# A change to a kernel

A Trainium2 kernel in raw Bass. Each change is traced through the code before it is run; then its result is given, and at the end why.

## The inputs

From the reference program:

~~~python
kernel_name = 'mk_xattn_ffn_d2_seqx_r4_46dfd6'
~~~

The reference program's inputs, by name, type and shape:

~~~text
x: float32 [2, 1024, 256]
ctx_768: float32 [2, 77, 192]
L0_xattn_Wq: float32 [256, 1024]
L0_xattn_Wk: float32 [192, 1024]
L0_xattn_Wv: float32 [192, 1024]
L0_xattn_Wo: float32 [1024, 256]
L0_xattn_bo: float32 [256]
L0_xattn_q_down: float32 [256, 32]
L0_xattn_q_up: float32 [32, 1024]
L0_xattn_q_alpha: float32 [1]
L0_xattn_k_down: float32 [192, 32]
L0_xattn_k_up: float32 [32, 1024]
L0_xattn_k_alpha: float32 [1]
L0_xattn_v_down: float32 [192, 32]
L0_xattn_v_up: float32 [32, 1024]
L0_xattn_v_alpha: float32 [1]
L0_xattn_o_down: float32 [1024, 32]
L0_xattn_o_up: float32 [32, 256]
L0_xattn_o_alpha: float32 [1]
L0_xattn_Wk_ipa: float32 [192, 1024]
L0_xattn_Wv_ipa: float32 [192, 1024]
L0_ffn_Wr1: float32 [256, 64]
L0_ffn_br1: float32 [64]
L0_ffn_Wr2: float32 [64, 8]
L0_ffn_br2: float32 [8]
L0_ffn_Ws1: float32 [256, 1024]
L0_ffn_bs1: float32 [1024]
L0_ffn_Ws2: float32 [1024, 256]
L0_ffn_bs2: float32 [256]
L0_ffn_We1: float32 [8, 256, 1024]
L0_ffn_be1: float32 [8, 1024]
L0_ffn_We2: float32 [8, 1024, 256]
L0_ffn_be2: float32 [8, 256]
L1_xattn_Wq: float32 [256, 256]
L1_xattn_bq: float32 [256]
L1_xattn_Wk: float32 [256, 192]
L1_xattn_bk: float32 [256]
L1_xattn_Wv: float32 [256, 192]
L1_xattn_bv: float32 [256]
L1_xattn_Wo: float32 [256, 256]
L1_xattn_bo: float32 [256]
L1_ffn_router_w: float32 [256, 8]
L1_ffn_w_in: float32 [8, 256, 256]
L1_ffn_b_in: float32 [8, 256]
L1_ffn_w_out: float32 [8, 256, 256]
L1_ffn_b_out: float32 [8, 256]
~~~

## The kernel

This version passes the check below. Parts that the changes do not touch are left out, as marked.

~~~python
import math
from contextlib import ExitStack
import concourse.bass as bass
from concourse import mybir
FP = mybir.dt.float32
FR = mybir.dt.float32r
I32 = mybir.dt.int32
ALU = mybir.AluOpType
ACT = mybir.ActivationFunctionType
AX = mybir.AxisListType
P = 128
NB, SEQ, D = 2, 1024, 256
TOK = NB * SEQ
NT = TOK // P
DK = D // P
KEYS, IPA, DC = 77, 4, 192
CP, CK = 96, 2
RANK = 32
E, TOPK = 8, 2
TOKEN, GATE, ROW = D, D + 1, D + 2
ST = 256
# ... lines 22 to 27 left out
LOW = 32
SPLIT = LOW + 1
class Layer:
    def __init__(self, n, heads, dh, segments, lora, hid, shared, func):
        self.n, self.heads, self.dh, self.segments = n, heads, dh, segments
        self.lora, self.hid, self.shared, self.func = lora, hid, shared, func
        self.scale = dh ** -0.5
        self.by_head = len(segments) == 1
        self.hp = P // dh
        self.groups = heads // self.hp
        self.n_g = self.hp * KEYS
        self.cols = heads * KEYS
        self.chunks = -(-self.cols // P)
# ... lines 41 to 43 left out
        self.c0 = [g * self.n_g // P for g in range(self.groups)]
# ... lines 45 to 47 left out
        self.tiles = ROUTED + self.sh_tiles
LAYERS = [
# ... lines 50 to 54 left out
class Stage:
    def __init__(self, sync, tensor, gpsimd, vector, scalar, evacuated):
        self.sync, self.tensor, self.gpsimd, self.vector, self.scalar = sync, tensor, gpsimd, vector, scalar
        self.evacuated = evacuated
# ... lines 59 to 84 left out
def wait(eng, sem, value):
    if not isinstance(value, int) or value > 0:
        eng.wait_ge(sem, value)
# ... lines 88 to 99 left out
    def load(self, sp):
        sp.dma_start(self.g.X[:], self.x.rearrange("(t p) d -> p t d", p=P)).then_inc(self.s_x, 16)
    def zero_slots(self, sp):
        rows = self.g.xs.rearrange("(a p) d -> p a d", p=P)
        sp.wait_ge(self.s_zf, 3)
        for a in range(0, rows.shape[1], 2):
            sp.dma_start(rows[:, a:a + 2, :], self.g.zero[:]).then_inc(self.g.s_zeroed, 16)
        for acc in self.g.acc[1:]:
            rows = acc[0:TOK].rearrange("(a p) d -> p a d", p=P)
            for a in range(0, NT, 2):
                sp.dma_start(rows[:, a:a + 2, :], self.g.zero[:, :, 0:D]).then_inc(self.g.s_zeroed, 16)
    def constants(self, pool):
        g, gp = self.g, self.nc.gpsimd
        gp.memset(g.ident[:], 0.0).then_inc(self.s_c, 1)
        gp.memset(g.before[:], 1.0).then_inc(self.s_c, 1)
        gp.memset(g.ones[:], 1.0).then_inc(self.s_c, 1)
        pool.wait_ge(self.s_c, 3)
        gp.affine_select(out=g.ident[:], in_=g.ident[:], compare_op=ALU.not_equal, fill=1.0,
                         base=0, pattern=[[-1, P]], channel_multiplier=1).then_inc(self.s_c, 1)
        gp.affine_select(out=g.before[:], in_=g.before[:], compare_op=ALU.is_gt, fill=0.0,
                         base=0, pattern=[[1, P]], channel_multiplier=-1).then_inc(self.s_c, 1)
        gp.iota(g.iota_e[:], pattern=[[0, NT], [1, E]], base=0, channel_multiplier=0,
                allow_small_or_imprecise_dtypes=True).then_inc(self.s_c, 1)
        gp.iota(g.iota_thr[:], pattern=[[0, E], [P, TOK // P]], base=0, channel_multiplier=0,
                allow_small_or_imprecise_dtypes=True).then_inc(self.s_c, 1)
        gp.iota(g.iota_tile[:], pattern=[[1, ROUTED], [0, E]], base=0, channel_multiplier=0,
                allow_small_or_imprecise_dtypes=True).then_inc(self.s_c, 1)
        gp.memset(g.zero[:, :, 0:D], 0.0).then_inc(self.s_zf, 1)
        gp.memset(g.zero[:, :, GATE:ROW], 0.0).then_inc(self.s_zf, 1)
        gp.iota(g.zero[:, :, TOKEN:GATE], pattern=[[0, 2], [1, 1]], base=TOK, channel_multiplier=1,
                allow_small_or_imprecise_dtypes=True).then_inc(self.s_zf, 1)
    def ones(self, dve):
        dve.wait_ge(self.s_c, 8)
        self.nc.vector.tensor_copy(self.g.ones_r[:], self.g.ones[:]).then_inc(self.s_st, 1)
    def tile_statistics(self, dve, t):
        if t == 0:
            dve.wait_ge(self.s_x, 16)
        self.nc.vector.bn_stats(self.g.stats[:, t, :], self.g.X[:, t, :]).then_inc(self.s_st, 1)
    def statistics(self, dve):
        g, v = self.g, self.nc.vector
        dve.wait_ge(self.s_st, 1 + NT)
        for t in range(NT):
            last = v.bn_aggr(g.mv[:, t, :], g.stats[:, t, :])
        last.then_inc(self.s_st, 1)
        dve.wait_ge(self.s_st, 2 + NT)
# ... lines 145 to 147 left out
        self.s_v, self.s_q, self.s_r = sem(tag + "_var_eps"), sem(tag + "_sqrt"), sem(tag + "_chain")
    def act(self, act):
        act.wait_ge(self.s_v, 1)
        self.nc.scalar.activation(self.g.sq[:], self.g.ve[:], ACT.Sqrt).then_inc(self.s_q, 1)
    def dve(self, dve):
        g, v, s_r = self.g, self.nc.vector, self.s_r
        v.tensor_scalar(g.ve[:], g.mv[:, :, 1], EPS, None, ALU.add).then_inc(self.s_v, 1)
        dve.wait_ge(self.s_q, 1)
        v.reciprocal(g.rstd[:], g.sq[:]).then_inc(s_r, 1)
        dve.wait_ge(s_r, 1)
        v.tensor_tensor(g.sq[:], g.rstd[:], g.rstd[:], ALU.mult).then_inc(s_r, 1)
        dve.wait_ge(s_r, 2)
        v.tensor_tensor(g.sq[:], g.sq[:], g.ve[:], ALU.mult).then_inc(s_r, 1)
        dve.wait_ge(s_r, 3)
        v.tensor_scalar(g.sq[:], g.sq[:], -0.5, 1.5, ALU.mult, ALU.add).then_inc(s_r, 1)
        dve.wait_ge(s_r, 4)
        v.tensor_tensor(g.rstd[:], g.rstd[:], g.sq[:], ALU.mult).then_inc(s_r, 1)
        dve.wait_ge(s_r, 5)
def first_setup(nc, ctx, own, g, L, w, sem, prepare):
    T = f"as{L.n}_"
    deviation = InverseDeviation(nc, g, sem, T + "ln")
    s_c, s_w = sem(T + "context_loaded"), [sem(f"{T}wk_wv_loaded{i}") for i in range(2)]
    s_q, s_lq = sem(T + "wq_wo_loaded"), sem(T + "low_rank_loaded")
    s_mask, s_zero, s_al = sem(T + "context_masked"), sem(T + "zeroed"), sem(T + "alpha")
    s_lk, s_low = sem(T + "ctx_lora"), sem(T + "ctx_lora_copied")
    s_ch, s_cl = sem(T + "context_high"), sem(T + "context_low")
    s_wh, s_wl = sem(T + "wk_wv_high"), sem(T + "wk_wv_low")
    s_kv, s_bh, s_bl = sem(T + "kv"), sem(T + "block_diagonal_high"), sem(T + "block_diagonal_low")
    s_u, s_us, s_uh, s_ul = sem(T + "low_rank"), sem(T + "wq_wo_sum"), sem(T + "wq_wo_high"), sem(T + "wq_wo_low")
    s_a, s_ahi, s_alo = sem(T + "a"), sem(T + "a_high"), sem(T + "a_low")
    s_b, s_bhi, s_blo = sem(T + "b"), sem(T + "b_high"), sem(T + "b_low")
    G, n, hp, dh = L.groups, L.n_g, L.hp, L.dh
    HD = L.heads * dh
    NC = 2 * CK
    JB = NB * KEYS
    org = KEYS - IPA
    with ExitStack() as staged:
        raw = [staged.enter_context(nc.sbuf_tensor(T + name, [P, NC, HD], FP)) for name in ("wk", "wv")]
        rh, rl = (staged.enter_context(nc.sbuf_tensor(T + name, [P, 1, 2, NC, P], FR)) for name in ("wh0", "wl0"))
    g.Bh[L.n], g.Bl[L.n] = (own.enter_context(nc.sbuf_tensor(f"{name}{L.n}", [P, NB, L.chunks, D], FR)) for name in ("B_high", "B_low"))
    sb = lambda name, shape, dt=FP: ctx.enter_context(nc.sbuf_tensor(T + name, shape, dt))
    pb = lambda name, shape: ctx.enter_context(nc.psum_tensor(T + name, shape, FP))
    wh, wl = (rh, sb("wh1", [P, 1, 2, NC, P], FR)), (rl, sb("wl1", [P, 1, 2, NC, P], FR))
    c, ci = sb("ctx", [CP, CK, NB, KEYS]), sb("ctx_ipa", [CP, CK, NB, KEYS])
    ch, cl = sb("ctx_high", [P, 1 + NC, JB], FR), sb("ctx_low", [P, 1 + NC, JB], FR)
    low = sb("low", [P, 2, JB])
    wq, wo, bo = sb("wq", [P, G, D]), sb("wo", [P, G, D]), sb("bo", [1, D])
    qh, ql = sb("qh", [P, 2, D], FR), sb("ql", [P, 2, D], FR)
    oh, ol = sb("oh", [P, G, D], FR), sb("ol", [P, G, D], FR)
    kd, vd = sb("kd", [CP, CK, RANK]), sb("vd", [CP, CK, RANK])
    qu, qd, od, ou = sb("qu", [RANK, HD]), sb("qd", [RANK, D]), sb("od", [RANK, HD]), sb("ou", [RANK, D])
    al, head0 = sb("al", [RANK, 4]), sb("head0", [1, P])
    kh, kl = sb("kh", [P, 2, NB, n], FR), sb("kl", [P, 2, NB, n], FR)
    vh, vl = sb("vh", [P, NB, sum(L.win)], FR), sb("vl", [P, NB, sum(L.win)], FR)
    ps_kv = pb("ps_kv", [P, 2, 2, 256])
    ps_u = pb("ps_u", [P, 2, 512])
    ps_a = pb("ps_a", [P, 2, 512])
    ps_b = pb("ps_b", [P, 2, 2, D])
    Ah, Al, Bh, Bl = g.Ah[L.n], g.Al[L.n], g.Bh[L.n], g.Bl[L.n]
    base = [sum(L.win[:gi]) for gi in range(G)]
    off = [base[gi] + gi * n - P * L.c0[gi] for gi in range(G)]
    b_items = [(b, c0, min(2, L.chunks - c0)) for b in range(NB) for c0 in range(0, L.chunks, 2)]
# ... lines 210 to 213 left out
    keys = lambda gi: slice(gi * n, (gi + 1) * n)
    def diagonal(gi, ks, vs):
        for hh in range(hp):
            rows, at = slice(dh * hh, dh * (hh + 1)), hh * KEYS
            for i, dst in enumerate((ks[rows, gi % 2, :, at:at + KEYS], vs[rows, :, at + off[gi]:at + off[gi] + KEYS])):
                yield dst, ps_kv[rows, gi % 2, i, 0:JB].rearrange("p (b j) -> p b j", b=NB)
    def sync(sp):
        for dst, src in small:
            sp.dma_start(dst[:], src).then_inc(s_c, 16)
        for i, s in enumerate(s_w):
            half = slice(i * HD // 2, (i + 1) * HD // 2)
            for dst, src in zip(raw, (w["wk"], w["wv"])):
                sp.dma_start(dst[:, :, half], src[:, :, half]).then_inc(s, 16)
            if i == 0:
                for dst, src in ranks:
                    sp.dma_start(dst[:], src).then_inc(s_lq, 16)
                for dst, src in outer:
                    sp.dma_start(dst[:], src).then_inc(s_q, 16)
        prepare.load(sp)
        prepare.zero_slots(sp)
    def tensor(pe):
        def keys_values(gi):
            pe.wait_ge(s_wl, 2 * (gi + 1))
            wait(pe, s_bl, gi - 1)
            for i in range(2):
                for k in range(NC):
                    j = k + 1 if k else i
                    last = product(nc, ps_kv[:, gi % 2, i, 0:JB], (wh[gi % 2][:, 0, i, k, :], wl[gi % 2][:, 0, i, k, :]),
                                   (ch[:, j, :], cl[:, j, :]), k == 0, k == NC - 1)
            last.then_inc(s_kv, 1)
        pe.wait_ge(s_c, 16 * len(small))
        pe.wait_ge(s_mask, 3)
        for i, down in enumerate((kd, vd)):
# ... lines 247 to 252 left out
        for gi in range(G):
# ... lines 254 to 268 left out
        for i, (b, c0, nch) in enumerate(b_items):
            wait(pe, s_blo, i - 1)
            for k in range(c0, c0 + nch):
# ... lines 272 to 275 left out
                for gi in over:
                    v0 = base[gi] + (k - L.c0[gi]) * P
# ... lines 278 to 280 left out
    def gpsimd(pool):
        gp = nc.gpsimd
        for zeros in (kh, kl, vh, vl):
            gp.memset(zeros[:].bitcast(FP), 0.0).then_inc(s_zero, 1)
        prepare.constants(pool)
        first = L.segments[0][1]
        gp.memset(head0[:, 0:first], 1.0).then_inc(s_zero, 1)
        gp.memset(head0[:, first:], 0.0).then_inc(s_zero, 1)
        for gi in range(G):
# ... lines 290 to 293 left out
    def vector(dve):
        v = nc.vector
        for zeros in (ch, cl):
# ... lines 297 to 309 left out
        for j, src in ((0, c[:, 0]), (1, c[:, 0]), (2, c[:, 1])):
# ... lines 311 to 318 left out
        v.tensor_scalar(ou[:], ou[:], al[:, 3:4], None, ALU.mult).then_inc(s_al, 1)
# ... lines 320 to 322 left out
        tiles = 0
        for gi in range(G):
            for r, dst in enumerate((wq, wo)):
                dve.wait_ge(s_u, 2 * gi + r + 1)
                v.tensor_tensor(dst[:, gi, :], dst[:, gi, :], ps_u[:, r, 0:D], ALU.add).then_inc(s_us, 1)
            for r, (src, high, dst) in enumerate(((wq, qh[:, gi % 2], ql[:, gi % 2]), (wo, oh[:, gi], ol[:, gi]))):
                dve.wait_ge(s_uh, 2 * gi + r + 1)
                v.tensor_tensor(dst, src[:, gi, :], high, ALU.subtract).then_inc(s_ul, 1)
            if gi + 1 < G:
                low_diagonal(gi + 1)
            for k in range(DK):
                dve.wait_ge(s_ahi, DK * gi + k + 1)
                v.tensor_tensor(Al[:, :, k, keys(gi)], ps_a[:, k, 0:NB * n].rearrange("p (b j) -> p b j", b=NB),
                                Ah[:, :, k, keys(gi)], ALU.subtract).then_inc(s_alo, 1)
# ... lines 337 to 343 left out
        for i, (b, k, nch) in enumerate(b_items):
            dve.wait_ge(s_bhi, i + 1)
            v.tensor_tensor(Bl[:, b, k:k + nch, :], ps_b[:, i % 2, 0:nch, :], Bh[:, b, k:k + nch, :], ALU.subtract).then_inc(s_blo, 1)
    def scalar(act):
        a = nc.scalar
        def high_w(gi):
            if gi % (G // 2) == 0:
                act.wait_ge(s_w[gi // (G // 2)], 32)
            wait(act, s_kv, gi - 1)
            for i in range(2):
                a.copy(wh[gi % 2][:, 0, i], raw[i][:, :, cols(gi)]).then_inc(s_wh, 1)
        def high_diagonal(gi):
            act.wait_ge(s_kv, gi + 1)
            wait(act, s_a, DK * (gi - 1))
            if gi == 0:
                act.wait_ge(s_zero, 6)
            for dst, src in diagonal(gi, kh, vh):
                last = a.copy(dst, src)
            last.then_inc(s_bh, 1)
        act.wait_ge(s_mask, 3)
        for j, src in ((0, c[:, 0]), (1, c[:, 0]), (2, c[:, 1])):
            a.copy(ch[0:CP, j], src.rearrange("p b j -> p (b j)"))
        a.copy(ch[0:CP, 3:], ci[:].rearrange("p k b j -> p k (b j)")).then_inc(s_ch, 1)
        act.wait_ge(s_al, 1)
        for i in range(2):
            act.wait_ge(s_lk, i + 1)
            a.activation(low[CP:P, i], ps_u[0:RANK, i, 0:JB], ACT.Copy, scale=al[:, 1 + i:2 + i]).then_inc(s_low, 1)
            act.wait_ge(s_low, i + 1)
            a.copy(ch[CP:P, i], low[CP:P, i]).then_inc(s_ch, 1)
# ... lines 373 to 375 left out
        for gi in range(G):
            for r, (src, dst) in enumerate(((wq, qh[:, gi % 2]), (wo, oh[:, gi]))):
                act.wait_ge(s_us, 2 * gi + r + 1)
                if r == 0:
                    wait(act, s_a, DK * (gi - 1))
                a.copy(dst, src[:, gi, :]).then_inc(s_uh, 1)
            if gi + 2 < G:
                high_w(gi + 2)
            if gi + 1 < G:
                high_diagonal(gi + 1)
            for k in range(DK):
                act.wait_ge(s_a, DK * gi + k + 1)
                a.copy(Ah[:, :, k, keys(gi)], ps_a[:, k, 0:NB * n].rearrange("p (b j) -> p b j", b=NB)).then_inc(s_ahi, 1)
        deviation.act(act)
        for i, (b, k, nch) in enumerate(b_items):
# ... lines 391 to 438 stand in the diff
    ps_kv = pb("ps_kv", [P, 2, 2, 256])
# ... lines 440 to 645 stand in the diff
    s_s, s_mx, s_sub, s_exp = sem(T + "scores"), sem(T + "max"), sem(T + "shifted"), sem(T + "exp")
    s_sum, s_inv, s_pn = sem(T + "sum"), sem(T + "inverse"), sem(T + "probs")
    s_pt, s_phi, s_plo = sem(T + "probs_transposed"), sem(T + "probs_high"), sem(T + "probs_low")
    s_o, s_res, s_bn, s_pad, s_aggr = sem(T + "out"), sem(T + "residual"), sem(T + "bn"), sem(T + "pad"), sem(T + "aggr")
    H, NS, CH = L.heads, len(L.segments), L.chunks
    sb = lambda name, shape, dt=FP: ctx.enter_context(nc.sbuf_tensor(T + name, shape, dt))
    pb = lambda name, shape: ctx.enter_context(nc.psum_tensor(T + name, shape, FP))
    xn = sb("xn", [P, 2, D])
    xh, xl = sb("xh", [P, 2, DK, P], FR), sb("xl", [P, 2, DK, P], FR)
    sm = sb("sm", [P, L.cols])
    pr = sb("pr", [P, 2, L.pad])
    mx, su, inv = sb("mx", [P, H, NS]), sb("su", [P, H, NS]), sb("inv", [P, H, NS])
    ph, pl = sb("ph", [P, CH, P], FR), sb("pl", [P, CH, P], FR)
    ps_x = pb("ps_x", [P, 512])
    NS2 = 2 if L.by_head else 1
    ps_s = pb("ps_s", [P, NS2, 512 * (-(-L.cols // 512))])
    ps_p = pb("ps_p", [P, 512 * (-(-L.pad // 512))])
    ps_o = pb("ps_o", [P, 512])
    NK, HB = L.banks, H // L.banks
    banked = [ps_s[:, i].rearrange("p (b x) -> p b x", b=NK)[:, :, 0:L.cols // NK] for i in range(NS2)]
    scores_of = [a.rearrange("p b (h j) -> p b h j", j=KEYS) for a in banked]
    shifted = sm[:, :].rearrange("p (b h j) -> p b h j", b=NK, j=KEYS)
    maxima = mx[:].rearrange("p (b h) s -> p b h s", b=NK)
    probs_t = ps_p[:, 0:L.pad].rearrange("p (c t) -> p c t", t=P)
    Ah, Al, Bh, Bl = g.Ah[L.n], g.Al[L.n], g.Bh[L.n], g.Bl[L.n]
    parts = (slice(0, 4), slice(4, CH))
    def steps(eng, body, cuts):
        for lo, hi in cuts:
# ... lines 674 to 676 left out
            else:
                with eng.Fori(lo, hi - 1, 2) as i:
# ... lines 679 to 841 left out
def allocate(nc, ctx, sem):
    sb = lambda name, shape, dt=FP: ctx.enter_context(nc.sbuf_tensor(name, shape, dt))
# ... lines 844 to 847 left out
    g.ident, g.before, g.ones = sb("ident", [P, P]), sb("before", [P, P]), sb("ones", [P, P])
# ... lines 849 to 851 left out
    g.zero = sb("zero", [P, 2, ROW])
    g.iota_tile = sb("iota_tile", [P, ROUTED, E])
    g.xs = nc.dram_tensor("slots_in", [SLOTS, ROW], FP, kind="Internal").ap()
    g.acc = [nc.dram_tensor(f"accumulated{a}", [TOK + P, D], FP, kind="Internal").ap() for a in range(ST // P)]
    g.Ah, g.Al, g.Bh, g.Bl = {}, {}, {}, {}
    return g
def attention_operands(nc, ctx, g, L):
    sb = lambda name, shape: ctx.enter_context(nc.sbuf_tensor(f"{name}{L.n}", shape, FR))
    g.Ah[L.n], g.Al[L.n] = sb("A_high", [P, NB, DK, L.cols]), sb("A_low", [P, NB, DK, L.cols])
    if not L.lora:
        g.Bh[L.n], g.Bl[L.n] = sb("B_high", [P, NB, L.chunks, D]), sb("B_low", [P, NB, L.chunks, D])
        g.row = sb("row", [P, NB, L.cols])
class Chain:
    def __init__(self, nc, sem, T):
        self.nc, self.sem, self.done = nc, sem(T + "chain"), 0
# ... lines 867 to 871 left out
        v, src, to, d = self.nc.vector, bufs[0], 1, 1
# ... lines 873 to 896 left out
class Dense:
    CT = 4
    def __init__(self, nc, ctx, g, L, w, sem):
        self.nc, self.g, self.L, self.w, self.sem = nc, g, L, w, sem
        T = self.T = "d_"
        sb = lambda name, shape, dt=FP: ctx.enter_context(nc.sbuf_tensor(T + name, shape, dt))
        self.NC, self.NE, self.W = NT // self.CT, E, DK * L.hid
        C = self.CT * P
# ... lines 905 to 914 left out
    def load(self, sp, e):
        q = e % 2
        wait(sp, self.s_w1l, e - 1)
        sp.dma_start(self.w1s[:, q, :], self.w["w1"][e]).then_inc(self.s_w1d[q], 16)
        wait(sp, self.s_w2l, e - 1)
        sp.dma_start(self.w2s[:, q, :], self.w["w2"][e]).then_inc(self.s_w2d[q], 16)
        wait(sp, self.s_h, self.L.m1 * self.NC * (e - 1))
        sp.dma_start(self.b1s[:, q, :], self.w["b1"][e]).then_inc(self.s_b1d[q], 16)
# ... lines 923 to 936 left out
    def prepare(self):
        nc, g, sem, T, CT, NC = self.nc, self.g, self.sem, self.T, self.CT, self.NC
        C = CT * P
        xh, xl, ex = self.xh, self.xl, self.ex
        deviation = InverseDeviation(nc, g, sem, T + "ln")
        s_w, s_rh, s_rl = sem(T + "router_loaded"), sem(T + "router_high"), sem(T + "router_low")
        s_xn, s_t = sem(T + "xn"), sem(T + "transposed")
        s_xh, s_xl = sem(T + "x_high"), sem(T + "x_low")
        s_r, s_rc, s_lg, s_mx, s_sh = (sem(T + n) for n in ("logits_t", "logits_t_copied", "logits", "max", "shifted"))
# ... lines 946 to 1034 left out
        nc, g, L, sem, T, CT, NC = self.nc, self.g, self.L, self.sem, self.T, self.CT, self.NC
# ... lines 1036 to 1038 left out
        s_m1, s_hh, s_hl, s_m2 = (sem(T + n) for n in ("first", "hidden_high", "hidden_low", "second"))
        s_h = self.s_h
        s_x, s_wt, s_out = (sem(T + n) for n in ("added", "weights", "stored"))
        chain = Chain(nc, sem, T)
        s_wtt, s_wtt_sb = sem(T + "weights_transposed"), sem(T + "weights_transposed_copied")
        s_bias, s_bias_x = sem(T + "bias"), sem(T + "bias_added")
# ... lines 1045 to 1197 left out
class Route:
    def __init__(self, nc, ctx, g, m, L, w, sem):
        self.nc, self.g, self.m, self.L, self.w, self.sem = nc, g, m, L, w, sem
        T = self.T = f"r{L.n}_"
        sb = lambda name, shape, dt=FP: ctx.enter_context(nc.sbuf_tensor(T + name, shape, dt))
# ... lines 1203 to 1205 left out
        self.is1, self.is2, self.both, self.slot = (t8(n) for n in ("is1", "is2", "both", "slot"))
# ... lines 1207 to 1212 left out
        self.up, self.down = t2("up"), t2("down")
# ... lines 1214 to 1220 left out
        self.s_w, self.s_xn, self.s_t = sem(T + "weights"), sem(T + "xn"), sem(T + "transposed")
# ... lines 1222 to 1225 left out
        self.deviation = InverseDeviation(nc, g, sem, T + "ln")
    CT, RH = 4, D // 4
    def staging(self, nc):
        T, CT, RH = self.T, self.CT, self.RH
# ... lines 1230 to 1236 left out
    def sync(self, sp):
        w = self.w
        for dst, src in ((self.r1[:], w["r1"]), (self.rb1[:], w["rb1"]), (self.r2[:], w["r2"]),
                         (self.rb2[:, 0, :], w["rb2"].to_broadcast([P, E]))):
            sp.dma_start(dst, src).then_inc(self.s_w, 16)
# ... lines 1242 to 1247 left out
        chunks = NT // CT
# ... lines 1249 to 1279 left out
        nc, chunks = self.nc, NT // self.CT
# ... lines 1281 to 1298 left out
        chunks = NT // CT
# ... lines 1300 to 1350 left out
        v, g, m, L, c = self.nc.vector, self.g, self.m, self.L, self.chain
        link, tile_e = c.link, self.tile_e
        past_p, past_s = self.ex[0:1, 0:PAIRS], self.far[0:1, 0:SINGLES]
        pairs, units, room, thr, single, up, down = self.pairs, self.units, self.room, self.thr, self.single, self.up, self.down
# ... lines 1355 to 1402 left out
def experts(nc, ctx, g, m, L, w, sem, router, idle, early):
# ... lines 1404 to 1439 left out
    S = L.sh_tiles
    ROWS = ST // P
# ... lines 1442 to 1503 left out
    def sync(sp):
        def load_w1(e, u, q):
            sp.dma_start(w1s[:, q, :], w["w1"][e].rearrange("a p n -> p (a n)")).then_inc(s_w1d[q], 16)
        def load_w2(e, u, q):
            sp.dma_start(w2s[:, q, :], w["w2"][e].rearrange("a p n -> p (a n)")).then_inc(s_w2d[q], 16)
        def step(j, q):
            static = isinstance(j, int)
            if not static or j < J:
                e = expert(sp, j, False)
                wait(sp, s_w1l, unit(j) - 1)
                load_w1(e, unit(j), 1 - q)
                wait(sp, s_xlo, j - 1)
                if static and j == S:
                    for half in m.s_sc:
                        sp.wait_ge(half, 16 * TOPK * NT // 2)
                if rows_of(j) == 1:
                    r0 = PAIRS * ST + (j - FIRST) * P
                    sp.dma_start(xin[:, q, 0, :], g.xs[r0:r0 + P, :]).then_inc(s_xl[q], 16)
                else:
                    rows = g.xs.rearrange("(j a p) d -> j p a d", p=P, a=ROWS)
                    rows = rows[j - S] if static else rows[bass.ds(j - S, 1)].rearrange("j p a d -> p (j a) d")
                    sp.dma_start(xin[:, q], rows).then_inc(s_xl[q], 16)
            if not static or S < j <= J:
                e = expert(sp, j - 1, False)
                wait(sp, s_w2l, unit(j - 1) - 1)
                load_w2(e, unit(j - 1), q)
        router.sync(sp)
        load_w1(slice(E, E + 1), 0, 0)
        load_w2(slice(E, E + 1), 0, 0)
        sp.dma_start(b1s[:], w["b1"].rearrange("e p m -> p e m")).then_inc(s_b1, 16)
        sp.dma_start(b2s[:], w["b2"].rearrange("(a e) d -> a e d", a=1).to_broadcast([P, NE, D])).then_inc(s_b2, 16)
        sp.wait_ge(router.s_eid, 1)
        step(S, S % 2)
        early.load(sp)
        steps(sp, step, S + 1, J + 1, (S + 3, FIRST - 1))
# ... lines 1539 to 1593 left out
    def scalar(act):
        def make(shared):
            def step(j, q):
# ... lines 1597 to 1603 left out
                if not static or 0 <= j < J:
# ... lines 1605 to 1608 left out
                    for mp in range(MP):
                        wait(act, s_m1, j * MP + mp + 1)
                        wait(act, s_hl, (j - 1) * MP + mp + 1)
                        for i in range(MG):
                            c = MG * mp + i
                            last = nc.scalar.activation(hf[:, c, 0:n], ps_h[:, (q * MP + mp) % 4, i, 0:n], L.func,
                                                        bias=b1s[:, e, c:c + 1])
# ... lines 1616 to 1620 left out
                if shared and not static or static and 0 <= j - 2 < S:
                    wait(act, s_sx, j - 1)
                    rows = g.acc[0][0:TOK].rearrange("(j a p) d -> j p a d", p=P, a=ROWS)
# ... lines 1624 to 1629 left out
                elif not static or j - 2 >= S:
                    wait(act, s_ev, j - 1)
                    n = j - 2 - S
                    for a in range(rows_of(j - 2)):
                        last = nc.scalar.activation(yo[:, q, a, :], yo[:, q, a, :], ACT.Copy,
                                                    scale=gate[:, n, a:a + 1] if static else gate[:, bass.ds(n, 1), a:a + 1])
# ... lines 1636 to 1653 left out
    def vector(dve):
        def make(shared):
            def step(j, q):
                static = isinstance(j, int)
                if not static or j + 1 < J:
                    if not is_shared(j + 1, shared):
# ... lines 1660 to 1662 left out
                        rows = slice(0, rows_of(j + 1))
# ... lines 1664 to 1673 left out
                if not static or 1 <= j <= J:
# ... lines 1675 to 1682 left out
                    rows = rows_of(j - 1)
# ... lines 1684 to 1713 left out
class Reload:
# ... lines 1715 to 1721 left out
    def sync(self, sp):
        for n in (ROUTED - 2, ROUTED - 1):
            sp.wait_ge(self.m.s_st[n % 2], self.m.stored(n))
        each = NT // self.PARTS
        for i, s in enumerate(self.s_x):
            ts = slice(i * each, (i + 1) * each)
            for acc, to in zip(self.g.acc, (self.g.X, self.other)):
                sp.dma_start(to[:, ts, :], acc[0:TOK].rearrange("(t p) d -> p t d", p=P)[:, ts, :]).then_inc(s, 16)
    def add(self, dve, t):
        each = NT // self.PARTS
        if t % each == 0:
            dve.wait_ge(self.s_x[t // each], 32)
        x = self.g.X[:, t, :]
        self.nc.vector.tensor_tensor(x, x, self.other[:, t, :], ALU.add).then_inc(self.s_sum, 1)
        dve.wait_ge(self.s_sum, t + 1)
        self.nc.vector.bn_stats(self.g.stats[:, t, :], x).then_inc(self.s_bn, 1)
    def statistics(self, dve):
        dve.wait_ge(self.s_bn, NT)
        for t in range(NT):
            last = self.nc.vector.bn_aggr(self.g.mv[:, t, :], self.g.stats[:, t, :])
        last.then_inc(self.s_bn, 1)
        dve.wait_ge(self.s_bn, NT + 1)
class Early:
    def __init__(self, space, w):
        HD = LAYERS[1].heads * LAYERS[1].dh
        G = LAYERS[1].groups
        shapes = {"ctx": [CP, CK, NB, KEYS], "wk": [CP, CK, HD], "wv": [CP, CK, HD], "wq": [P, G, D], "wo": [P, G, D],
                  "bo": [1, D], "bq": [P, G], "bk": [P, G], "bv": [P, G]}
        self.w, self.tiles, at = w, {}, 0
        for name, shape in shapes.items():
            n = math.prod(shape[1:])
            flat = space[0:shape[0], at:at + n]
            dims = [f"d{i}" for i in range(len(shape) - 1)]
            sizes = {d: size for d, size in zip(dims[1:], shape[2:])}
            self.tiles[name] = flat.rearrange(f"p ({' '.join(dims)}) -> p {' '.join(dims)}", **sizes)
            at += n
    def semaphores(self, sem):
        self.s_w, self.s_wk, self.s_wv, self.s_wq = (sem("early_" + n) for n in ("ctx", "wk", "wv", "wq_wo"))
    def load(self, sp):
        for names, loaded in ((("ctx",), self.s_w), (("wk", "bk"), self.s_wk), (("wv", "bv"), self.s_wv),
                              (("wq", "wo", "bo", "bq"), self.s_wq)):
            for name in names:
                sp.dma_start(self.tiles[name][:], self.w[name]).then_inc(loaded, 16)
def build(nc, t, out):
    with ExitStack() as ctx:
        handles = []
        def sem(name):
            handles.append(nc.alloc_semaphore(name=name))
            return handles[-1]
        g = allocate(nc, ctx, sem)
        part = lambda p: {k[len(p):]: a for k, a in t.items() if k.startswith(p)}
        weights = lambda L: {**part(f"a{L.n}_"), "ctx": t["ctx"]}
        def attend(own, L, prepare, before, early, after):
            with ExitStack() as setup:
# ... lines 1776 to 1782 stand in the diff
            attention_operands(nc, own, g, L0)
            run(nc, *attend(own, L0, Prepare(nc, g, t["x"], sem), None, None, None))
        m = Shared()
        sb = lambda name, shape, dt=FP: ctx.enter_context(nc.sbuf_tensor(f"m{L0.n}_{name}", shape, dt))
        m.slots, m.eid = sb("slots", [P, TOPK, NT], I32), sb("tile_expert", [1, L0.tiles + 1], I32)
        m.token, m.gate = sb("token", [P, ROUTED, ST // P], I32), sb("gate", [P, ROUTED, ST // P])
        m.space = sb("xn", [P, NT * ROW])
        m.yo = sb("yo", [P, 2, ST // P, D])
        m.xn = m.space[:].rearrange("p (t d) -> p t d", t=NT)
        early = Early(m.space, weights(L1))
        idle = [h for h in handles if h is not g.s_zeroed]
        early.semaphores(sem)
        m.s_sc = [sem(f"m{L0.n}_scattered{q}") for q in range(2)]
        with ExitStack() as mix:
            w = part(f"m{L0.n}_")
            router = Route(nc, mix, g, m, L0, w, sem)
            mixture = experts(nc, mix, g, m, L0, w, sem, router, idle, early)
        with ExitStack() as own:
            attention_operands(nc, own, g, L1)
            before = Reload(nc, own, g, m, L1, sem)
            run(nc, mixture, *attend(own, L1, None, before, early, mixture))
        for h in idle:
            nc.release_semaphore(h)
        with ExitStack() as last:
            dense = Dense(nc, last, g, L1, part(f"m{L1.n}_"), sem)
            dense.prepare()
            dense.run(out)
def host_layouts(inputs):
# ... lines 1811 to 1814 left out
    out["ctx"] = c(f["ctx_768"].transpose(2, 0, 1).reshape(CK, CP, NB, KEYS).transpose(1, 0, 2, 3))
    rows = lambda a, p: c(a.reshape(a.shape[0] // p, p, a.shape[1]).transpose(1, 0, 2))
# ... lines 1817 to 1834 left out
    def experts(p, w1, b1, w2, b2):
        n, _, hid = w1.shape
# ... lines 1837 to 1867 left out
~~~

## The check

Each version is built for the chip and then run in the instruction-level simulator with its race detector on. The run must end, and the outputs must be finite and agree with the reference within bounds. A version can fail by a data race, a semaphore race, a deadlock, NaN or inf, wrong values, a read of memory that it has not written, or a refusal by the build. The simulator fills memory that was never written with NaN and refuses most reads of bytes that still belong to an earlier tile.

## Change 1, to the kernel above

~~~diff
--- before.py
+++ after.py
@@ -391,48 +391,20 @@
             act.wait_ge(s_b, i + 1)
             a.copy(Bh[:, b, k:k + nch, :], ps_b[:, i % 2, 0:nch, :]).then_inc(s_bhi, 1)
     return Stage(sync, tensor, gpsimd, vector, scalar, (s_blo, len(b_items)))
-def attention_setup(nc, ctx, g, L, w, sem, prepare, before, early, after):
+def second_setup(nc, ctx, g, L, sem, before, early, after):
     T = f"as{L.n}_"
-    s_lq = sem(T + "low_rank_loaded")
     deviation = InverseDeviation(nc, g, sem, T + "ln")
-    s_mask = sem(T + "context_masked")
-    s_zero, s_row, s_al = sem(T + "zeroed"), sem(T + "row_zeroed"), sem(T + "alpha")
-    s_lk, s_lk_sb = sem(T + "ctx_lora"), sem(T + "ctx_lora_copied")
-    s_kv, s_bd = sem(T + "kv"), sem(T + "block_diagonal")
-    s_u, s_u_sb = sem(T + "low_rank"), sem(T + "low_rank_copied")
+    s_zk, s_zv, s_zh, s_row = sem(T + "k_zeroed"), sem(T + "v_zeroed"), sem(T + "head_mask"), sem(T + "row_zeroed")
+    s_kv, s_bk, s_bv = sem(T + "kv"), sem(T + "k_block_diagonal"), sem(T + "v_block_diagonal")
+    s_u, s_uh, s_ul = sem(T + "k_bias_row"), sem(T + "k_bias_row_high"), sem(T + "k_bias_row_low")
     s_a, s_ahi, s_alo = sem(T + "a"), sem(T + "a_high"), sem(T + "a_low")
     s_b, s_bhi, s_blo = sem(T + "b"), sem(T + "b_high"), sem(T + "b_low")
-    s_r = sem(T + "rows")
     G, n, hp, dh = L.groups, L.n_g, L.hp, L.dh
     HD = L.heads * dh
-    org = KEYS - IPA
-    KA = min(DK, 512 // n)
+    JB = NB * KEYS
     sb = lambda name, shape, dt=FP: ctx.enter_context(nc.sbuf_tensor(T + name, shape, dt))
     pb = lambda name, shape: ctx.enter_context(nc.psum_tensor(T + name, shape, FP))
-    if early:
-        c, wk, wv, wq, wo, bo, bq, bk, bv = (early.tiles[n] for n in ("ctx", "wk", "wv", "wq", "wo", "bo", "bq", "bk", "bv"))
-        s_w, s_wk, s_wv, s_wq = early.s_w, early.s_wk, early.s_wv, early.s_wq
-        n_w, n_wk, n_wv, n_wq = 1, 2, 2, 4
-    else:
-        c = sb("ctx", [CP, CK, NB, KEYS])
-        wk, wv = sb("wk", [CP, CK, HD]), sb("wv", [CP, CK, HD])
-        wq, wo = sb("wq", [P, G, D]), sb("wo", [P, G, D])
-        bo = sb("bo", [1, D])
-        s_w, s_wk, s_wv, s_wq = (sem(T + n) for n in ("context_loaded", "wk_loaded", "wv_loaded", "wq_wo_loaded"))
-        ci = sb("ctx_ipa", [CP, CK, NB, KEYS])
-        wki, wvi = sb("wki", [CP, CK, HD]), sb("wvi", [CP, CK, HD])
-        kd, vd = sb("kd", [CP, CK, RANK]), sb("vd", [CP, CK, RANK])
-        ku, vu = sb("ku", [RANK, HD]), sb("vu", [RANK, HD])
-        qu, qd = sb("qu", [RANK, HD]), sb("qd", [RANK, D])
-        od, ou = sb("od", [RANK, HD]), sb("ou", [RANK, D])
-        al = sb("al", [RANK, 4])
-        loads = [(kd, w["kd"]), (vd, w["vd"]), (al, w["alphas"].to_broadcast([RANK, 4])), (c, w["ctx"]), (ci, w["ctx"])]
-        loads_k = [(wk, w["wk"]), (ku, w["ku"]), (wki, w["wki"])]
-        loads_v = [(wv, w["wv"]), (vu, w["vu"]), (wvi, w["wvi"])]
-        loads_q = [(wq, w["wq"]), (wo, w["wo"]), (bo, w["bo"])]
-        loads_lq = [(qu, w["qu"]), (qd, w["qd"]), (od, w["od"]), (ou, w["ou"])]
-        low = sb("low", [RANK, 2, NB, KEYS])
-        n_w, n_wk, n_wv, n_wq = len(loads), len(loads_k), len(loads_v), len(loads_q)
+    c, wk, wv, wq, wo, bo, bq, bk, bv = (early.tiles[n] for n in ("ctx", "wk", "wv", "wq", "wo", "bo", "bq", "bk", "bv"))
     head0 = sb("head0", [1, P])
     kbd = sb("kbd", [P, G, NB, n])
     vbd = sb("vbd", [P, NB, sum(L.win)])
@@ -440,206 +412,107 @@
     ps_u = pb("ps_u", [P, 2, 512])
     ps_a = pb("ps_a", [P, 2, 512])
     ps_b = pb("ps_b", [P, 2, 2, D])
-    half_a = lambda i: ps_a[:, i % 2, 0:KA * n].rearrange("p (k j) -> p k j", k=KA)
     base = [sum(L.win[:gi]) for gi in range(G)]
     off = [base[gi] + gi * n - P * L.c0[gi] for gi in range(G)]
-    a_items = [(b, k) for b in range(NB) for k in range(0, DK, KA)]
-    b_items = [(b, ch, min(2, L.chunks - ch)) for b in range(NB) for ch in range(0, L.chunks, 2)]
-    def first_head(eng):
-        keys = L.segments[0][1]
-        eng.memset(head0[:, 0:keys], 1.0).then_inc(s_zero, 1)
-        eng.memset(head0[:, keys:], 0.0).then_inc(s_zero, 1)
-    def sync(sp):
-        groups = () if early else ((loads, s_w), (loads_k, s_wk), (loads_v, s_wv), (loads_lq, s_lq), (loads_q, s_wq))
-        for group, loaded in groups:
-            for dst, src in group:
-                sp.dma_start(dst[:], src).then_inc(loaded, 16)
-        if prepare:
-            prepare.load(sp)
-        if prepare:
-            prepare.zero_slots(sp)
-        if before:
-            before.sync(sp)
-    n_u = 2
+    a_items = [(gi, b, k) for gi in range(G) for b in range(NB) for k in range(DK)]
+    b_items = [(b, c0, min(2, L.chunks - c0)) for b in range(NB) for c0 in range(0, L.chunks, 2)]
+    keys = lambda gi: slice(gi * n, (gi + 1) * n)
+    kv = lambda rows, gi, i: ps_kv[rows, gi % 2, i, 0:JB].rearrange("p (b j) -> p b j", b=NB)
+    first = L.segments[0][1]
     def tensor(pe):
         stage_over(pe, after)
-        pe.wait_ge(s_w, 16 * n_w)
-        if L.lora:
-            pe.wait_ge(s_mask, 2)
-            for i, down in enumerate((kd, vd)):
+        pe.wait_ge(early.s_w, 16)
+        for gi in range(G):
+            for i, (weights, loaded) in enumerate(((wk, early.s_wk), (wv, early.s_wv))):
+                if gi == 0:
+                    pe.wait_ge(loaded, 32)
                 for k in range(CK):
-                    last = nc.tensor.matmul(ps_u[0:RANK, i, 0:NB * KEYS], down[:, k, :], c[:, k], start=k == 0, stop=k == CK - 1)
-                last.then_inc(s_lk, 1)
-        def keys_values(gi):
-            wait(pe, s_bd, gi - 1)
-            for i, (main, ipa, up) in enumerate(((wk, wki, ku), (wv, wvi, vu)) if L.lora else ((wk, 0, 0), (wv, 0, 0))):
-                gs = slice(gi * P, gi * P + P)
-                if gi == 0:
-                    pe.wait_ge((s_wk, s_wv)[i], 16 * (n_wk, n_wv)[i])
-                parts = [(main[:, k, gs], c[:, k]) for k in range(CK)]
-                if L.lora:
-                    parts += [(ipa[:, k, gs], ci[:, k]) for k in range(CK)]
-                    parts.append((up[:, gs], low[:, i]))
-                for lhs, rhs in parts:
-                    if rhs is parts[-1][1] and L.lora and gi == 0 and i == 0:
-                        pe.wait_ge(s_lk_sb, 2)
-                    last = nc.tensor.matmul(ps_kv[:, gi % 2, i, 0:NB * KEYS], lhs, rhs, start=rhs is parts[0][1],
-                                            stop=rhs is parts[-1][1])
+                    last = nc.tensor.matmul(ps_kv[:, gi % 2, i, 0:JB], weights[:, k, gi * P:(gi + 1) * P], c[:, k],
+                                            start=k == 0, stop=k == CK - 1)
             last.then_inc(s_kv, 1)
-        keys_values(0)
-        keys_values(1)
-        if L.lora:
-            pe.wait_ge(s_al, 2)
-        for gi in range(G):
-            gs = slice(gi * P, gi * P + P)
-            if L.lora:
-                for r, (up, down) in enumerate(((qu, qd), (od, ou))):
-                    wait(pe, s_u_sb, gi * n_u + r - 1)
-                    nc.tensor.matmul(ps_u[:, r, 0:D], up[:, gs], down[:], start=True, stop=True).then_inc(s_u, 1)
-            if gi + 2 < G:
-                keys_values(gi + 2)
-            if gi == 0:
-                pe.wait_ge(s_wq, 16 * n_wq)
-            pe.wait_ge(s_bd, gi + 1)
-            if not L.lora:
-                for b in range(NB):
-                    wait(pe, s_u_sb, gi * n_u + b - 1)
-                    nc.tensor.matmul(ps_u[0:1, b, 0:n], bq[:, gi:gi + 1], kbd[:, gi, b, :], start=True,
-                                     stop=True).then_inc(s_u, 1)
-            else:
-                pe.wait_ge(s_u_sb, gi * n_u + 2)
-            for j, (b, k0) in enumerate(a_items):
-                a = gi * len(a_items) + j
-                wait(pe, s_alo, a - 1)
-                for k in range(k0, k0 + KA):
-                    last = nc.tensor.matmul(half_a(a)[:, k - k0, :], wq[:, gi, k * P:(k + 1) * P], kbd[:, gi, b, :],
-                                            start=True, stop=True)
-                last.then_inc(s_a, 1)
-        for i, (b, ch0, nch) in enumerate(b_items):
+        pe.wait_ge(early.s_wq, 64)
+        for a, (gi, b, k) in enumerate(a_items):
+            if (b, k) == (0, 0):
+                pe.wait_ge(s_bk, gi + 1)
+                for r in range(NB):
+                    wait(pe, s_ul, gi * NB + r - 1)
+                    nc.tensor.matmul(ps_u[0:1, r, 0:n], bq[:, gi:gi + 1], kbd[:, gi, r, :], start=True, stop=True).then_inc(s_u, 1)
+            wait(pe, s_alo, a - 1)
+            nc.tensor.matmul(ps_a[:, a % 2, 0:n], wq[:, gi, k * P:(k + 1) * P], kbd[:, gi, b, :], start=True, stop=True).then_inc(s_a, 1)
+        pe.wait_ge(s_bv, G)
+        pe.wait_ge(s_zh, 2)
+        for i, (b, c0, nch) in enumerate(b_items):
             wait(pe, s_blo, i - 1)
-            for ch in range(ch0, ch0 + nch):
+            for ch in range(c0, c0 + nch):
                 over = [gi for gi in range(G) if gi * n < (ch + 1) * P and (gi + 1) * n > ch * P]
                 for gi in over:
                     v0 = base[gi] + (ch - L.c0[gi]) * P
-                    last = nc.tensor.matmul(ps_b[:, i % 2, ch - ch0, :], vbd[:, b, v0:v0 + P], wo[:, gi, :],
+                    last = nc.tensor.matmul(ps_b[:, i % 2, ch - c0, :], vbd[:, b, v0:v0 + P], wo[:, gi, :],
                                             start=gi == over[0], stop=ch > 0 and gi == over[-1])
                 if ch == 0:
                     last = nc.tensor.matmul(ps_b[:, i % 2, 0, :], head0[:], bo[:], start=False, stop=True)
             last.then_inc(s_b, 1)
     def gpsimd(pool):
         stage_over(pool, after)
-        if prepare:
-            prepare.constants(pool)
-        if L.lora:
-            nc.gpsimd.memset(kbd[:], 0.0).then_inc(s_zero, 1)
-            first_head(nc.gpsimd)
-        if early:
-            nc.gpsimd.memset(g.row[:].bitcast(FP), 0.0).then_inc(s_row, 1)
+        gp = nc.gpsimd
+        gp.memset(g.row[:].bitcast(FP), 0.0).then_inc(s_row, 1)
+        gp.memset(head0[:, 0:first], 1.0).then_inc(s_zh, 1)
+        gp.memset(head0[:, first:], 0.0).then_inc(s_zh, 1)
     def vector(dve):
         stage_over(dve, after)
-        if not L.lora:
-            first_head(nc.vector)
-            for zeros in (kbd, vbd):
-                nc.vector.memset(zeros[:], 0.0).then_inc(s_zero, 1)
-        if L.lora:
-            dve.wait_ge(s_w, 16 * n_w)
-            nc.vector.memset(c[:, :, :, org:], 0.0).then_inc(s_mask, 1)
-            nc.vector.memset(ci[:, :, :, 0:org], 0.0).then_inc(s_mask, 1)
-            nc.vector.tensor_scalar(al[:], al[:], 1.0 / RANK, None, ALU.mult).then_inc(s_al, 1)
-            nc.vector.memset(vbd[:], 0.0).then_inc(s_zero, 1)
-            prepare.ones(dve)
-            dve.wait_ge(s_al, 1)
-            dve.wait_ge(s_lq, 16 * len(loads_lq))
-            nc.vector.tensor_scalar(qd[:], qd[:], al[:, 0:1], None, ALU.mult)
-            nc.vector.tensor_scalar(ou[:], ou[:], al[:, 3:4], None, ALU.mult).then_inc(s_al, 1)
-        dve.wait_ge(s_zero, 4)
-        def block_diagonal(gi):
+        v = nc.vector
+        v.memset(vbd[:], 0.0).then_inc(s_zv, 1)
+        dve.wait_ge(s_zv, 1)
+        dve.wait_ge(early.s_wv, 32)
+        for gi in range(G):
             dve.wait_ge(s_kv, gi + 1)
             for hh in range(hp):
-                rows = slice(dh * hh, dh * (hh + 1))
-                for i in range(2):
-                    src = ps_kv[rows, gi % 2, i, 0:NB * KEYS].rearrange("p (b j) -> p b j", b=NB)
-                    at = hh * KEYS + (off[gi] if i else 0)
-                    dst = vbd[rows, :, at:at + KEYS] if i else kbd[rows, gi, :, at:at + KEYS]
-                    if L.lora:
-                        last = nc.vector.tensor_copy(dst, src)
-                    else:
-                        last = nc.vector.tensor_scalar(dst, src, (bv if i else bk)[rows, gi:gi + 1], None, ALU.add)
-            last.then_inc(s_bd, 1)
-        added = [0]
-        def add_tile():
-            if added[0] < NT:
-                if before:
-                    before.add(dve, added[0])
-                else:
-                    prepare.tile_statistics(dve, added[0])
-                added[0] += 1
-        if not L.lora:
-            dve.wait_ge(s_wk, 16 * n_wk)
-            dve.wait_ge(s_wv, 16 * n_wv)
-        block_diagonal(0)
-        block_diagonal(1)
-        dve.wait_ge(s_wq, 16 * n_wq)
-        for gi in range(G):
-            if L.lora:
-                for r, dst in enumerate((wq, wo)):
-                    dve.wait_ge(s_u, gi * n_u + r + 1)
-                    nc.vector.tensor_tensor(dst[:, gi, :], dst[:, gi, :], ps_u[:, r, 0:D], ALU.add).then_inc(s_u_sb, 1)
-            if gi + 2 < G:
-                block_diagonal(gi + 2)
-            if not L.lora:
-                for b in range(NB):
-                    u = gi * n_u + b
-                    if u == 0:
-                        dve.wait_ge(s_row, 1)
-                    dve.wait_ge(s_u, u + 1)
-                    nc.vector.tensor_copy(g.row[0:1, b, gi * n:(gi + 1) * n], ps_u[0:1, u % 2, 0:n]).then_inc(s_r, 1)
-                    dve.wait_ge(s_r, 1 + u)
-                    nc.vector.tensor_tensor(g.row[LOW:SPLIT, b, gi * n:(gi + 1) * n], ps_u[0:1, u % 2, 0:n],
-                                            g.row[0:1, b, gi * n:(gi + 1) * n], ALU.subtract).then_inc(s_u_sb, 1)
-            for j, (b, k0) in enumerate(a_items):
-                a = gi * len(a_items) + j
-                dve.wait_ge(s_ahi, a + 1)
-                at = (slice(None), b, slice(k0, k0 + KA), slice(gi * n, (gi + 1) * n))
-                nc.vector.tensor_tensor(g.Al[L.n][at], half_a(a), g.Ah[L.n][at], ALU.subtract).then_inc(s_alo, 1)
-                for _ in range(KA):
-                    if gi > 0:
-                        add_tile()
-            if prepare and gi == G - 2:
-                prepare.statistics(dve)
-                deviation.dve(dve)
-        for i, (b, ch, nch) in enumerate(b_items):
+                rows, at = slice(dh * hh, dh * (hh + 1)), hh * KEYS + off[gi]
+                last = v.tensor_scalar(vbd[rows, :, at:at + KEYS], kv(rows, gi, 1), bv[rows, gi:gi + 1], None, ALU.add)
+            last.then_inc(s_bv, 1)
+        for a, (gi, b, k) in enumerate(a_items):
+            if (b, k) == (0, 0):
+                for r in range(NB):
+                    dve.wait_ge(s_uh, gi * NB + r + 1)
+                    v.tensor_tensor(g.row[LOW:SPLIT, r, keys(gi)], ps_u[0:1, r, 0:n], g.row[0:1, r, keys(gi)], ALU.subtract).then_inc(s_ul, 1)
+            dve.wait_ge(s_ahi, a + 1)
+            v.tensor_tensor(g.Al[L.n][:, b, k, keys(gi)], ps_a[:, a % 2, 0:n], g.Ah[L.n][:, b, k, keys(gi)], ALU.subtract).then_inc(s_alo, 1)
+        tiles = 0
+        for i, (b, c0, nch) in enumerate(b_items):
+            for _ in range(2):
+                before.add(dve, tiles)
+                tiles += 1
             dve.wait_ge(s_bhi, i + 1)
-            nc.vector.tensor_tensor(g.Bl[L.n][:, b, ch:ch + nch, :], ps_b[:, i % 2, 0:nch, :],
-                                    g.Bh[L.n][:, b, ch:ch + nch, :], ALU.subtract).then_inc(s_blo, 1)
-            for _ in range(nch):
-                add_tile()
-        while added[0] < NT:
-            add_tile()
-        if before:
-            before.statistics(dve)
-            deviation.dve(dve)
+            v.tensor_tensor(g.Bl[L.n][:, b, c0:c0 + nch, :], ps_b[:, i % 2, 0:nch, :], g.Bh[L.n][:, b, c0:c0 + nch, :], ALU.subtract).then_inc(s_blo, 1)
+        for t in range(tiles, NT):
+            before.add(dve, t)
+        before.statistics(dve)
+        deviation.dve(dve)
     def scalar(act):
         stage_over(act, after)
-        if L.lora:
-            act.wait_ge(s_al, 1)
-            for i in range(2):
-                act.wait_ge(s_lk, i + 1)
-                nc.scalar.activation(low[:, i], ps_u[0:RANK, i, 0:NB * KEYS].rearrange("p (b j) -> p b j", b=NB),
-                                     ACT.Copy, scale=al[:, 1 + i:2 + i]).then_inc(s_lk_sb, 1)
+        a_ = nc.scalar
+        a_.copy(kbd[:].rearrange("p g b j -> p (g b j)"), g.zero[:, 0, 0:1].to_broadcast([P, G * NB * n])).then_inc(s_zk, 1)
+        act.wait_ge(s_zk, 1)
+        act.wait_ge(early.s_wk, 32)
         for gi in range(G):
-            for j, (b, k0) in enumerate(a_items):
-                a = gi * len(a_items) + j
-                act.wait_ge(s_a, a + 1)
-                nc.scalar.copy(g.Ah[L.n][:, b, k0:k0 + KA, gi * n:(gi + 1) * n], half_a(a)).then_inc(s_ahi, 1)
-            if prepare and gi == G - 2:
-                deviation.act(act)
-        for i, (b, ch, nch) in enumerate(b_items):
+            act.wait_ge(s_kv, gi + 1)
+            for hh in range(hp):
+                rows, at = slice(dh * hh, dh * (hh + 1)), hh * KEYS
+                last = a_.activation(kbd[rows, gi, :, at:at + KEYS], kv(rows, gi, 0), ACT.Identity, bias=bk[rows, gi:gi + 1])
+            last.then_inc(s_bk, 1)
+        act.wait_ge(s_row, 1)
+        for a, (gi, b, k) in enumerate(a_items):
+            if (b, k) == (0, 0):
+                for r in range(NB):
+                    act.wait_ge(s_u, gi * NB + r + 1)
+                    a_.copy(g.row[0:1, r, keys(gi)], ps_u[0:1, r, 0:n]).then_inc(s_uh, 1)
+            act.wait_ge(s_a, a + 1)
+            a_.copy(g.Ah[L.n][:, b, k, keys(gi)], ps_a[:, a % 2, 0:n]).then_inc(s_ahi, 1)
+        for i, (b, c0, nch) in enumerate(b_items):
             act.wait_ge(s_b, i + 1)
-            nc.scalar.copy(g.Bh[L.n][:, b, ch:ch + nch, :], ps_b[:, i % 2, 0:nch, :]).then_inc(s_bhi, 1)
-        if before:
-            deviation.act(act)
-    return Stage(sync, tensor, gpsimd, vector, scalar, (s_blo, len(b_items)))
+            a_.copy(g.Bh[L.n][:, b, c0:c0 + nch, :], ps_b[:, i % 2, 0:nch, :]).then_inc(s_bhi, 1)
+        deviation.act(act)
+    return Stage(before.sync, tensor, gpsimd, vector, scalar, (s_blo, len(b_items)))
 def attention(nc, ctx, g, L, sem, after):
     T = f"at{L.n}_"
     s_xn, s_xt, s_xhi, s_xlo = sem(T + "xn"), sem(T + "x_transposed"), sem(T + "x_high"), sem(T + "x_low")
@@ -1776,7 +1649,7 @@
                 if L.lora:
                     first = first_setup(nc, setup, own, g, L, weights(L), sem, prepare)
                 else:
-                    first = attention_setup(nc, setup, g, L, weights(L), sem, prepare, before, early, after)
+                    first = second_setup(nc, setup, g, L, sem, before, early, after)
             return first, attention(nc, own, g, L, sem, first)
         L0, L1 = LAYERS
         with ExitStack() as own:
~~~

### Trace

1. The diff, hunk by hunk.
- Hunk 1: `attention_setup` becomes `second_setup`. The lora branch, `s_zero`, `s_bd`, `s_u_sb`, `s_r` and `KA` go. New semaphores are `s_zk`, `s_zv`, `s_zh`, `s_bk`, `s_bv`, `s_uh`, `s_ul`. The operands come from `early.tiles`.
- Hunk 2, tensor: all K/V matmuls into `ps_kv` run first in one loop, without `wait(pe, s_bd, gi - 1)`. Then come `a_items` over (gi, b, k), then `b_items` behind `s_bv` and `s_zh`.
- Hunk 2, gpsimd: takes over the `head0` memsets.
- Hunk 2, vector: zeroes `vbd`, evacuates only the V part of `ps_kv`, writes the low part of `g.row`, and runs `before.add` inside the `b_items` loop.
- Hunk 2, scalar: zeroes `kbd` from `g.zero`, evacuates the K part of `ps_kv`, and writes the high part of `g.row`. The sync stage becomes `before.sync`.
- Hunk 3: `build` calls `second_setup` for the layer without lora.

2. Layout of `ps_kv`. The line `ps_kv = pb("ps_kv", [P, 2, 2, 256])` is unchanged. Per partition it is 2·2·256 fp32 = 4096 bytes, two banks. Index `gi % 2` steps 512 fp32 = 2048 bytes, one bank. Index `i` steps 256 fp32 = 1024 bytes, half a bank. With JB = 154, K of group gi lies at bytes 0..616 and V at bytes 1024..1640 of the same bank. All four PSUM tiles here are 4096 bytes, so together they fill the 8 banks, and each tile starts on a bank boundary.

3. Who reads that bank after `last.then_inc(s_kv, 1)`? Before the change, VectorE alone read both halves in `block_diagonal`. Now two engines do.
- ScalarE: `act.wait_ge(s_kv, gi + 1)`, then `a_.activation(kbd[rows, gi, ...], kv(rows, gi, 0), ACT.Identity, ...)`.
- VectorE: `dve.wait_ge(s_kv, gi + 1)`, then `v.tensor_scalar(vbd[...], kv(rows, gi, 1), ...)`.

For gi = 0 both are released by `s_kv` = 1. Both start with hh = 0, `rows = slice(0, dh)`, which begins in quadrant 0 of bank 0 of `ps_kv`. For gi = 1 both are released by `s_kv` = 2 and read bank 1, on the same partitions again.

4. Does anything order these two readers? ScalarE's waits before its loop are `s_zk` (its own), `early.s_wk` (a DMA) and `s_kv` (TensorE). VectorE's are `s_zv` (its own), `early.s_wv` and `s_kv`. ScalarE never waits on `s_bv`; VectorE never waits on `s_bk`. Only TensorE waits on those two, later. The Trainium skill, "PSUM — Partial Sum Buffer", states that two different engines on one bank and 32-partition quadrant at once raise a collision error, a ScalarE read against a VectorE read included, and also at disjoint columns. It advises guarding by bank and quadrant rather than by address. The two reads are therefore an unordered bank conflict from the first group on, whatever G is.

5. How the passing `first_setup` treats the same tile. There ScalarE's `high_diagonal` copies both halves and increments `s_bh`; a separate `s_bl` counts the low part, whose body is left out. In the printed high/low pairs elsewhere, VectorE always waits for ScalarE's increment (`s_ahi`, `s_bhi`) before touching the same bank. The new K/V split has no such wait.

6. Reuse of `ps_kv` by TensorE. The removed `keys_values` began with `wait(pe, s_bd, gi - 1)`: gi = 2 waited for `s_bd` ≥ 1. The new loop has waits only at `gi == 0`. For gi = 2 the matmul with `start=True` would write bank 0 while the group-0 readers may still be in it. This matters only if G > 2. The values in `LAYERS` are left out, so G for L1 cannot be read. If G = 2, each bank is written once and the wait is unneeded; if larger, it is a second data race, the same class of failure.

7. Inside TensorE: K (i = 0) runs k = 0, 1 to completion, then V starts with `start=True` in the same bank. That clears the written-bits but keeps K's data, and K's group is already closed. Matmuls complete in program order, so the one increment on the last covers both halves. This sequence is sound.

8. Zeroing of `kbd`. The source `g.zero[:, 0, 0:1]` was written by `gp.memset(g.zero[:, :, 0:D], 0.0)` in `constants` during layer 0, on all 128 partitions, and `g.zero` lives in the outer `ctx`. The ordering across stages rests on `run` and `stage_over`, which are left out. `act.wait_ge(s_zk, 1)` orders the fill before the diagonal writes. `dve.wait_ge(s_zv, 1)` does the same for `vbd`. The bias `bk` is covered by `early.s_wk` = 32 (wk and bk), `bv` by `early.s_wv` = 32.

9. `ps_u` and `g.row`. For gi = 0, r = 0, 1 the waits on `s_ul` are −1 and 0 and are skipped. For gi = 1, r = 0 the wait is `s_ul` ≥ 1, which VectorE gives after reading bank r = 0 for group 0; r = 1 needs 2. ScalarE copies after `s_u`, VectorE subtracts after `s_uh`, so on each bank the chain is TensorE, ScalarE, VectorE. `act.wait_ge(s_row, 1)` orders the memset before the first high copy, and VectorE inherits it through `s_uh`. No overlap on a bank remains.

10. `ps_a`. Item a uses bank a % 2; `wait(pe, s_alo, a - 1)` for a = 2 needs item 0's subtraction done, which follows `s_ahi` ≥ 1. There are 4 items per group. At a = 4, TensorE needs `s_bk` ≥ 2 (given in ScalarE's first loop) and `s_ul` ≥ 1, 2 (given at a = 0). No cycle forms. `early.s_wq` = 64 matches four loads.

11. `ps_b` and the reload. `s_bv` ≥ G and `s_zh` ≥ 2 cover `vbd` and `head0`. The `before.add` calls take two tiles per item; they stay within NT = 16 if `len(b_items)` ≤ 8, that is `L.chunks` ≤ 8, a value left out. VectorE's `deviation.dve` follows its last `s_blo`, and ScalarE's `deviation.act` follows its last `s_bhi`, so `s_v` and `s_q` are both reachable.

12. Weighing. The unordered ScalarE and VectorE reads of one `ps_kv` bank and quadrant (steps 3 and 4) exist for every G and arise at the first group. The missing reuse wait (step 6) adds a write-against-read race if G > 2. Apart from the ordering across stages (step 8), the other new accesses are closed by printed waits. The remaining doubt is that both accesses in step 4 are reads of disjoint bytes, which the detector must count as a bank conflict. The forecast is a data race in the form of a PSUM bank conflict on `ps_kv`.

Verdict before the run: it fails with a data race (chance of passing: 17 in 100).

### Result

The version failed with a data race.

~~~text
PsumBankConflict: PSUM bank conflict (core 0): DVE READ(as1_ps_kv) and the earlier Activation READ(as1_ps_kv) both use PSUM bank 0, partitions 0-31, and nothing orders them: the earlier instruction is Activation instruction #650 and engine DVE is only synchronized with Activation instructions through #646.
Prior Instruction I-8777 : ACT Activation wait:S[as1_kv]>=1 out=[dt.float32@as1_kbd_set:[[1232, 32], [308, 2], [1, 77]]] in=[dt.float32@as1_ps_kv_set:[[1024, 32], [1, 154]], dt.float32@m0_xn_set+2614:[[4128, 32], [1, 1]], 1, 0] func=ActivationFunctionType.Identity 
Current Instruction I-6787 : DVE TensorScalarPtr wait:S[as1_kv]>=1 out=[dt.float32@as1_vbd_set:[[1536, 32], [768, 2], [1, 77]]] in=[dt.float32@as1_ps_kv_set+256:[[1024, 32], [1, 154]], dt.float32@m0_xn_set+2616:[[4128, 32], [1, 1]]] op0=AluOpType.add reverse0=False op1=AluOpType.bypass reverse1=False apply_transpose=False is_tensor_scalar_addr=False is_scalar_tensor_tensor=False is_tensor_tensor_scan=False negate_second_output=False 
~~~

## Trying a fix

Steps 3 and 4 found it: Activation #650 and the DVE `TensorScalarPtr`, both released by `as1_kv` >= 1, share bank 0, partitions 0-31; DVE knows Activation only through #646. VectorE must additionally wait for each group's `s_bk`, as the other high/low pairs do.

~~~diff
--- before.py
+++ after.py
@@ -467,4 +467,5 @@
         for gi in range(G):
             dve.wait_ge(s_kv, gi + 1)
+            dve.wait_ge(s_bk, gi + 1)
             for hh in range(hp):
                 rows, at = slice(dh * hh, dh * (hh + 1)), hh * KEYS + off[gi]
~~~

`s_bk` rises after a group's last K read, so VectorE enters a bank only once ScalarE has left it. ScalarE's first loop waits on nothing from VectorE, so no cycle forms. In the message `kbd` spans 1232 elements, 616 per group: G is 2, and step 6's reuse never occurs. Six `b_items` take 12 of 16 tiles. A hidden fault in the unprinted `stage_over` remains the main risk, a small one. Chance of passing: 87 in 100.

The patched version passed the check.

The run confirms the cause; nothing here ran on a chip. The patch cures the fault and keeps the split, but a group's V reads no longer overlap its K reads, even in different quadrants. "VectorE must additionally wait" is too strong: ScalarE could wait on `s_bv`, or V could take the banks of `ps_b`, which TensorE otherwise writes only after `s_bv` reaches G. The dropped reuse wait is harmless only while G is at most 2.

## Why change 1 failed

The rule that decides the case comes from the Trainium skill, "PSUM — Partial Sum Buffer": two engines may not use one bank and quadrant at once, reads and disjoint columns included. Before the change, `block_diagonal` read both halves on VectorE, so one engine held the bank and no wait was needed between the reads.

On a chip an overlap raises `PSUM_COLLISION` and mostly gives the readers wrong data.

The trace in hindsight. The forecast was right, and by the right cause. Step 4 decided it, on the layout of step 2 and the shared `s_kv` wait of step 3.

The message settles step 12's doubt: two reads at disjoint columns count as a bank conflict. With G = 2, step 6's missing wait causes no second race, and the patched version passes without it. Step 11's bound closes too: n = 308 gives 616 columns, 5 chunks and 6 items. Steps 5, 6, 8 and 11 rested on left-out lines and said so. Step 4's lists of waits omit the `stage_over` call that opens both bodies, whose lines are left out; the message shows that it does not order the two reads.

To carry over. When a change splits the accesses to one PSUM tile between two engines, turn each index into bytes and check whether the two accesses share a 2 KiB bank and quadrant. If they do and nothing orders them, they need separate banks or quadrants, or waits that order them, directly or through a third engine, even when both are reads at disjoint columns.
